# A change to a kernel

A Trainium2 kernel in raw Bass. Each change is traced through the code before it is run; then its result is given, and at the end why.

## The inputs

From the reference program:

~~~python
kernel_name = 'mk_lm_tower_d1_tok_ids256_r4_24edc1'
~~~

The reference program's inputs, by name, type and shape:

~~~text
x: int32 [64, 128]
fside_BS_t: float32 [64, 128]
L0_tok_weight: float32 [64, 256]
L0_attn_Wq: float32 [64, 512]
L0_attn_Wk: float32 [64, 512]
L0_attn_Wv: float32 [64, 512]
L0_attn_Wo: float32 [512, 64]
L0_ffn_router_w1: float32 [64, 32]
L0_ffn_router_b1: float32 [32]
L0_ffn_router_w2: float32 [32, 6]
L0_ffn_router_b2: float32 [6]
L0_ffn_expert_w1: float32 [6, 64, 64]
L0_ffn_expert_b1: float32 [6, 64]
L0_ffn_expert_w2: float32 [6, 64, 64]
L0_ffn_expert_b2: float32 [6, 64]
L0_ffn_expert_w3: float32 [6, 64, 64]
L0_ffn_expert_b3: float32 [6, 64]
~~~

## The kernel

This version passes the check below. Parts that the changes do not touch are left out, as marked.

~~~python
from contextlib import ExitStack
import concourse.bass as bass
from concourse import mybir
F32 = mybir.dt.float32
F32R = mybir.dt.float32r
BF16 = mybir.dt.bfloat16
I32 = mybir.dt.int32
ALU = mybir.AluOpType
ACT = mybir.ActivationFunctionType
AX = mybir.AxisListType
P = 128
D = 64
HEADS = 8
NV = 256
VK = NV // P
NB = 64
S = 128
E = 6
PAIRS = E // 2
EPS = 1e-5
SCALE = float(D) ** 0.5
CG = 8
NG = NV // CG
FB = 16
NF = D // FB
# ... lines 26 to 34 left out
HEAD_ORDER = (0, 2, 4, 6, 1, 3, 5, 7)
T_BANKS = (2, 3, 4, 0)
TB = 8
# ... lines 38 to 54 stand in the diff
        def sb(name, shape, dt=F32, where=ctx):
            return where.enter_context(nc.sbuf_tensor(name, shape, dt))
        PS = ctx.enter_context(nc.psum_tensor("PS", [P, 8, 512], F32))
        cst = sb("cst", [P, C_END])
        ident = cst[:, C_ID:C_ID + P]
        table = sb("table", [P, VK, D])
        xt_i = sb("xt_i", [P, NB], I32)
# ... lines 62 to 79 stand in the diff
        b3hi, b3lo = sb("b3hi", [D, D], F32R, att), sb("b3lo", [D, D], F32, att)
        b3t = sb("b3t", [D, 2, D], F32, att)
        selb2 = sb("selb2", [P, PAIRS, D], F32, att)
        lnt = sb("lnt", [P, 6, VK], F32, att)
        nT = sb("nT", [P, NV], F32, att)
        NDhi, NDlo = sb("NDhi", [P, NV], F32R, att), sb("NDlo", [P, NV], F32R, att)
        xt_f = sb("xt_f", [P, NB], F32, att)
        iota_b = sb("iota_b", [P, NV], BF16, att)
# ... lines 88 to 94 stand in the diff
        setup = ExitStack()
        xc0 = sb("xc0", [P, VK, D], F32, setup)
        sq0 = sb("sq0", [P, VK, D], F32, setup)
        nn0 = sb("nn0", [P, VK, 2, D], F32, setup)
# ... lines 99 to 106 left out
        TS = sb("TS", [P, NG, 2, CG, HEADS], F32R, setup)
        OHt = sb("OHt", [P, 2, OB, NV], BF16, setup)
        As = [sb(f"As{i}", [P, 4, NV], F32, setup) for i in range(2)]
# ... lines 110 to 133 stand in the diff
        WB = [sb(f"WB{i}", [P, PAIRS, TOK]) for i in range(RING)]
        GG = [sb(f"GG{i}", [D, HT]) for i in range(RING)]
        GP = sb("GP", [D, HT], F32R)
        H1 = [sb(f"H1{q}", [P, TOK]) for q in range(PAIRS)]
        H2g = [sb(f"H2g{q}", [P, TOK]) for q in range(PAIRS)]
        OT = sb("OT", [P, HT])
        Y = [sb(f"Y{i}", [P, TB, D]) for i in range(2)]
# ... lines 141 to 163 stand in the diff
        wb_ld = [sem(f"wb_ld{i}") for i in range(RING)]
        gg_ld = [sem(f"gg_ld{i}") for i in range(RING)]
        gg_zero, gp_hi, gp_ready = sem("gg_zero"), sem("gp_hi"), sem("gp_ready")
# ... lines 167 to 177 stand in the diff
            eng.wait_ge(gs_act, 2 * n + 2)
            eng.wait_ge(gs_dve, 2 * n + 2)
            if n == 0:
                eng.wait_ge(ah_dve, 4)
                eng.wait_ge(ah_pool, 4)
                eng.wait_ge(cnt_sb, 1)
                eng.wait_ge(vo_ready, 1)
            if half >= G2_RING and n % 2 == 0:
                eng.wait_ge(o_ps, 4 * ((half - G2_RING) // 2 + 1))
# ... lines 187 to 190 left out
        def unit_sent(eng, n):
            eng.wait_ge(sent_pool[n % GS_RING], 16 * POOL_DMAS * (n // GS_RING + 1))
# ... lines 193 to 196 left out
        def two_banks(b):
            return PS[:, b:b + 2, :].rearrange("p b n -> p (b n)")
        def l2_bank(q):
            return B_X if q == 2 else B_L2
# ... lines 201 to 211 left out
        def over(ap, n):
            return ap.unsqueeze(2).broadcast_to([ap.shape[0], ap.shape[1], n])
# ... lines 214 to 217 left out
        @block.sync
        def _(sp):
            sp.dma_start(table[:], tab.rearrange("(k p) d -> p k d", p=P)).then_inc(ld_tab, 16)
# ... lines 221 to 239 stand in the diff
            x_load(sp, 2)
            for i in range(STEPS + LAG):
                if i < STEPS:
                    if i + 3 < STEPS:
                        sp.wait_ge(oh_b, VK * (i + 2))
                        x_load(sp, i + 3)
                    sp.wait_ge(gt_sb, i + 1)
                    if i >= RING:
                        sp.wait_ge(wb_ld[i % RING], 32 * (i // RING))
                        sp.wait_ge(gg_ld[i % RING], 128 * (i // RING))
                    sp.dma_start(gate_dram[i % RING].rearrange("e (t k) -> t e k", k=S),
                                 GT[i % 2][:]).then_inc(gate_st[i % 2], 16)
                    sp.wait_ge(gate_st[i % 2], 16 * (i // 2 + 1))
                    if i >= RING:
                        sp.wait_ge(h2_sb, PAIRS * (i - RING + 1))
                        sp.wait_ge(gp_ready, i - RING + 1)
                    for e in range(2):
                        src = gate_dram[i % RING].rearrange("(q e) k -> e q k", e=2)[e:e + 1]
                        sp.dma_start(WB[i % RING][e * D:(e + 1) * D, :, :],
                                     src.broadcast_to([D, PAIRS, TOK])).then_inc(wb_ld[i % RING], 16)
                    if i == 0:
                        sp.wait_ge(gg_zero, RING)
                    for w in range(2):
                        for u in range(2):
                            for z in range(2):
# ... lines 265 to 267 left out
                                ).then_inc(gg_ld[i % RING], 16)
                if i >= LAG:
                    s = i - LAG
                    sp.wait_ge(y_sb, s + 1)
                    sp.dma_start(out[s * TB:(s + 1) * TB].rearrange("t p f -> p t f"),
                                 Y[s % 2][:]).then_inc(y_st[s % 2], 16)
            for i in range(2):
                sp.wait_ge(y_st[i], 16 * (STEPS // 2))
        @block.gpsimd
# ... lines 277 to 287 stand in the diff
            pool.wait_ge(const_ready, 2)
            pool.tensor_tensor(lnt[:, 3, :], lnt[:, 2, :], mhalf[:, 0:VK], ALU.pow).then_inc(ln0_pool, 1)
            for t in range(1, 8, 2):
                pool.wait_ge(ah_hi_act, t // 2 + 1)
                rows = slice(4 * t, 4 * t + 4)
                pool.tensor_tensor(AH[D:P, rows, :], As[t % 2][D:P], AH[D:P, rows, :].bitcast(F32),
                                   ALU.subtract).then_inc(ah_pool, 1)
            for n in range(UNITS):
                send_unit(pool, n, range(POOL_DMAS), sent_pool)
            pool.wait_ge(o_ps, NF * 4)
# ... lines 298 to 309 stand in the diff
                pool.wait_ge(r1_ok, i + 1)
                pool.tensor_tensor(r2[i % 2][:], r1[:], upper(r1[:]), ALU.subtract).then_inc(r2_ok, 1)
            def normalise(i):
# ... lines 313 to 323 stand in the diff
                if i + 1 < STEPS:
                    normalise(i + 1)
# ... lines 326 to 332 stand in the diff
                        .then_inc(gp_ready, 1)
                if i + 3 < STEPS:
                    cut(i + 3)
# ... lines 336 to 341 stand in the diff
            act.dma_start(b2_s[:], b2).then_inc(ld_b, 16)
            act.dma_start(b3_s[:], b3).then_inc(ld_b, 16)
            act.dma_start(W3s[:], w3.rearrange("(q p) o -> p q o", p=P)).then_inc(ld_w3, 16)
            act.wait_ge(wvo_ps, 1)
            for odd in range(2):
                act.activation(WVO[:, odd::2, :], PS[0:D, 5 + 2 * odd, 0:4 * D].rearrange("p (h o) -> p h o", o=D),
                               ACT.Copy).then_inc(wvo_sb, 1)
            act.wait_ge(nT_ps, 1)
            act.activation(nT[:], PS[:, 6, 0:NV], ACT.Copy).then_inc(nT_sb, 1)
# ... lines 351 to 354 left out
            for k in range(VK):
                act.wait_ge(vo_ps, k + 1)
                act.activation(VOs[:, k, :], PS[:, 6 + k, :], ACT.Copy).then_inc(vo_sb, 1)
# ... lines 358 to 376 left out
            def bd(n):
# ... lines 378 to 381 left out
                for c in range(BD_DVE, CG):
                    ins = act.activation(BD[n % BD_RING][:, :, :, c, :], vo_slice(n), ACT.Copy,
                                         scale=cst[:, C_MASK + c:C_MASK + c + 1])
                ins.then_inc(bd_act, 1)
            def o_evac(m):
# ... lines 387 to 389 left out
                act.activation(O1[m % 2][:], PS[:, B_O + m % 2, :], ACT.Copy).then_inc(o_sb, 1)
            bd(0)
            bd(1)
            for n in range(UNITS):
                if n >= GS_RING:
                    unit_sent(act, n - GS_RING)
                for j in (0, 2):
                    act.wait_ge(g_ps, 4 * n + j + 1)
                    act.activation(Gs[n % GS_RING][:, 2 * j:2 * j + 2, :].rearrange("p g a -> p (g a)"),
                                   PS[:, B_G + j, :], ACT.Copy).then_inc(gs_act, 1)
# ... lines 400 to 403 left out
            for m in range(4 * (NF - 1), 4 * NF):
                o_evac(m)
            def relu1(s, q):
# ... lines 407 to 413 stand in the diff
                    act.wait_ge(y_sb, i - H_RING + 1)
                act.activation(H2[i % H_RING][:].rearrange("p t f -> p (t f)"), PS[:, B_H, :], ACT.Copy)\
                   .then_inc(h_sb, 1)
            def gates_hi(s):
                act.wait_ge(gg_ld[s % RING], 128 * (s // RING + 1))
                if s >= 1:
                    act.wait_ge(l3_ps, s)
# ... lines 421 to 443 stand in the diff
                a, b, s, ahead = i < STEPS, i >= LAG, i - LAG, i + 1 < STEPS
                if ahead:
                    squares(i + 1)
# ... lines 447 to 471 stand in the diff
                    take_h(i + 2)
                if ahead:
                    rows_out(i + 1)
                if b:
                    act.wait_ge(l3_ps, s + 1)
                    act.activation(OT[:], PS[:, B_Y, :], ACT.Copy).then_inc(ot_sb, 1)
                if a:
# ... lines 479 to 481 left out
                    act.activation(GT[i % 2][:], PS[0:TB * E, B_L2, 0:P], ACT.Copy).then_inc(gt_sb, 1)
        @block.tensor
        def _(pe):
            pe.wait_ge(ld_v, 16)
            pe.wait_ge(ld_o, 16)
            for h in HEAD_ORDER:
                rows = slice(D * (h % 2), D * (h % 2) + D)
# ... lines 489 to 523 left out
            for x, h in enumerate(HEAD_ORDER):
                rows = slice(D * (h % 2), D * (h % 2) + D)
# ... lines 526 to 604 left out
            def gather(i):
                pe.wait_ge(oh_b, VK * (i + 1))
                pe.wait_ge(r2_ok, i + 1)
                if i == 0:
                    pe.wait_ge(h_tab, NF * 4 * VK)
# ... lines 610 to 612 left out
                for t in range(TB):
                    for k in range(VK):
                        for x, part in enumerate(parts):
                            ins = pe.matmul(PS[:, B_H, t * D:(t + 1) * D], OH[i % 2][:, k, t * S:(t + 1) * S],
                                            part[:, k, t * D:(t + 1) * D], start=(k == 0 and x == 0),
# ... lines 618 to 651 stand in the diff
                pe.wait_ge(gate_ready, i + 1)
                if i >= 1:
                    pe.wait_ge(gt_sb, i)
                if i >= LAG:
                    pe.wait_ge(h2_sb, PAIRS * (i - LAG + 1))
                pe.transpose(PS[0:TB * E, B_L2, 0:P], gate[:].rearrange("p t e -> p (t e)"), ident)\
                  .then_inc(gt_ps, 1)
# ... lines 659 to 669 stand in the diff
                if s == 0 and q == 0:
                    pe.wait_ge(ld_w2, 32)
# ... lines 672 to 683 stand in the diff
                if q == 0:
                    if s >= 1:
                        pe.wait_ge(y_sb, s)
                    if s + LAG < STEPS:
                        pe.wait_ge(rt_dve, RT * (s + LAG) + 1)
# ... lines 689 to 691 left out
                if q == PAIRS - 1:
                    pe.wait_ge(gp_ready, s + 1)
                    ins = pe.matmul(PS[:, B_Y, :], BB[:].rearrange("p u o -> p (u o)"), GP[:], start=False, stop=True,
                                    skip_group_check=True)
# ... lines 696 to 705 left out
            for i in range(STEPS + LAG):
                a, b, s, ahead = i < STEPS, i >= LAG, i - LAG, i + 1 < STEPS
# ... lines 708 to 734 left out
        def _(dve):
            dve.wait_ge(ld_tab, 16)
            dve.tensor_reduce(lnt[:, 0, :], table[:], AX.X, ALU.add).then_inc(ln0, 1)
            dve.wait_ge(ln0, 1)
            dve.scalar_tensor_tensor(out=xc0[:], in0=lnt[:, 0, :].unsqueeze(2).broadcast_to([P, VK, D]),
                                     scalar=-1.0 / D, in1=table[:], op0=ALU.mult, op1=ALU.add).then_inc(ln0, 1)
            dve.wait_ge(ln0, 2)
            dve.tensor_tensor(sq0[:], xc0[:], xc0[:], ALU.mult).then_inc(ln0, 1)
            dve.wait_ge(ln0, 3)
            dve.tensor_reduce(lnt[:, 1, :], sq0[:], AX.X, ALU.add).then_inc(ln0, 1)
            dve.wait_ge(ld_c, 16)
            dve.wait_ge(ld_x, 16)
            dve.tensor_copy(iota_b[:], cst[:, C_ROW:C_ROW + NV]).then_inc(x_f, 1)
            dve.tensor_copy(xt_f[:], xt_i[:]).then_inc(x_f, 1)
            dve.wait_ge(x_f, 2)
            def one_hots(a):
                if a >= 2:
                    dve.wait_ge(cnt_ps, a - 1)
                for b in range(OB):
                    ins = dve.tensor_scalar(OHt[:, a % 2, b, :], iota_b[:], xt_f[:, OB * a + b:OB * a + b + 1],
                                            None, ALU.is_equal)
# ... lines 756 to 761 stand in the diff
                                  ALU.mult).then_inc(ln0, 1)
            dve.wait_ge(nT_sb, 1)
            dve.tensor_copy(NDhi[:], nT[:]).then_inc(nd_hi, 1)
            dve.wait_ge(nd_hi, 1)
            dve.tensor_tensor(NDlo[:], nT[:], NDhi[:].bitcast(F32), ALU.subtract).then_inc(nd_lo, 1)
# ... lines 767 to 772 left out
            ins.then_inc(sel_dve, 1)
            dve.tensor_scalar(nb2_s[:], b2_s[:], -1.0, None, ALU.mult).then_inc(sel_dve, 1)
            for b in range(4):
                dve.wait_ge(t_hi, b + 1)
                v = head_pair(TS[D:P, :, 0], b)
                dve.tensor_tensor(v, PS[D:P, T_BANKS[b], :].rearrange("p (h g c) -> p h g c", h=2, c=CG),
                                  v.bitcast(F32), ALU.subtract).then_inc(t_lo, 1)
# ... lines 780 to 783 left out
            for t in range(8):
                if t % 2 == 0:
                    rows = slice(4 * t, 4 * t + 4)
# ... lines 787 to 810 left out
            def table_rows(m):
                fg, j = divmod(m, 4)
                dve.wait_ge(ot_ps, m + 1)
                for k in range(VK):
                    f0 = fg * FB + 2 * j
                    o = Htab[:, k].rearrange("p b (f2 u f) -> p f2 u f b", u=2, f=FB // 2)[:, fg, :, 2 * j:2 * j + 2, :]
                    e = table[:, k].rearrange("p (f2 u f) -> p f2 u f", u=2, f=FB // 2)[:, fg, :, 2 * j:2 * j + 2]
                    for f in range(2):
                        src = PS[:, B_OT + m % 2, (2 * f + k) * P:(2 * f + k + 1) * P].rearrange(
                            "p (u b) -> p u b", u=2)
                        ins = dve.scalar_tensor_tensor(
                            out=o[:, :, f, :], in0=src, scalar=0.0,
                            in1=e[:, :, f].unsqueeze(2).broadcast_to([P, 2, NB]), op0=ALU.max, op1=ALU.add)
                    ins.then_inc(h_tab, 1)
            def mixture_weights(n):
                if n == 0:
                    dve.wait_ge(bias_ps, 1)
# ... lines 828 to 850 stand in the diff
                        dve.scalar_tensor_tensor(out=BB[:, u, :], in0=b3lo[:],
                                                 scalar=cst[0:D, C_BM + 2 + u:C_BM + 3 + u], in1=b3t[:, u, :],
                                                 op0=ALU.mult, op1=ALU.add).then_inc(bias_dve, 1)
            bd(0)
            bd(1)
            for n in range(UNITS):
# ... lines 857 to 863 left out
                    bd(n + 2)
                mixture_weights(n)
# ... lines 866 to 873 stand in the diff
                    dve.wait_ge(h_ps, i - 1)
# ... lines 875 to 880 stand in the diff
                    dve.wait_ge(h_tab, NF * 4 * VK)
                else:
                    dve.wait_ge(h_ps, i)
                dve.tensor_tensor(r1[:], h, upper(h), ALU.subtract).then_inc(r1_ok, 1)
                dve.wait_ge(r1_ok, i + 1)
                dve.tensor_tensor(r2[i % 2][:], r1[:], upper(r1[:]), ALU.subtract).then_inc(r2_ok, 1)
            def centre(i):
                dve.wait_ge(h_sb, i + 1)
                dve.tensor_reduce(st[:, 0, :], H2[i % H_RING][:], AX.X, ALU.add).then_inc(ln_dve, 1)
                dve.wait_ge(ln_dve, 4 * i + 1)
                dve.scalar_tensor_tensor(out=xc[:], in0=over(st[:, 0, :], D), scalar=-1.0 / D,
                                         in1=H2[i % H_RING][:], op0=ALU.mult, op1=ALU.add).then_inc(ln_dve, 1)
            def variance(i):
                dve.wait_ge(ln_act, i + 1)
                dve.tensor_reduce(st[:, 1, :], sq[:], AX.X, ALU.add).then_inc(ln_dve, 1)
# ... lines 896 to 903 stand in the diff
                    dve.wait_ge(wb_ld[s % RING], 32 * (s // RING + 1))
                if s >= 1 and q == 0:
# ... lines 906 to 915 stand in the diff
                ins.then_inc(rt_dve, 1)
# ... lines 917 to 963 stand in the diff
                    dve.wait_ge(y_st[s % 2], 16 * (s // 2))
                dve.tensor_tensor(Y[s % 2][:].rearrange("p (u j) o -> p u j o", u=2),
# ... lines 966 to 973 stand in the diff
            cut(1)
            normalise(0)
            one_hot_ids(2)
            centre(1)
            cut(2)
            for i in range(STEPS + LAG):
# ... lines 980 to 987 stand in the diff
                    normalise(i + 1)
                if a:
# ... lines 990 to 1006 left out
def shape_constants():
# ... lines 1008 to 1014 left out
    for w in range(2):
        for u in range(2):
            for z in range(2):
                for e in range(E):
# ... lines 1019 to 1024 stand in the diff
                for i in range(CG):
                    c[:, C_ROW + k * P + home(r, m) + 4 * i] = k * P + (r * UG + m) * CG + i
    return c
def kernel(x, fside_BS_t, L0_tok_weight, L0_attn_Wq, L0_attn_Wk, L0_attn_Wv, L0_attn_Wo,
# ... lines 1029 to 1036 left out
                 for n, w in (("q", L0_attn_Wq), ("v", L0_attn_Wv))}
    wo = np.asarray(L0_attn_Wo).reshape(D, HEADS * D)
    b3_rows = np.zeros((D, D), np.asarray(L0_ffn_expert_b3).dtype)
# ... lines 1040 to 1046 stand in the diff
        "consts": shape_constants(),
        "tab": np.asarray(L0_tok_weight).T,
        "wk": np.asarray(L0_attn_Wk).reshape(D, D, HEADS).transpose(0, 2, 1).reshape(D, HEADS * D),
# ... lines 1050 to 1061 stand in the diff
        "b3": b3_rows,
    }
    nc = bacc.Bacc("TRN2", target_bir_lowering=False, num_devices=1)
    args = []
    for name in _NAMES:
        arrays[name] = np.ascontiguousarray(arrays[name])
        args.append(nc.dram_tensor(name, arrays[name].shape, mybir.dt.from_np(arrays[name].dtype),
                                   kind="ExternalInput").ap())
# ... lines 1070 to 1073 left out
~~~

## The check

Each version is built for the chip and then run in the instruction-level simulator with its race detector on. The run must end, and the outputs must be finite and agree with the reference within bounds. A version can fail by a data race, a semaphore race, a deadlock, NaN or inf, wrong values, a read of memory that it has not written, or a refusal by the build. The simulator fills memory that was never written with NaN and refuses most reads of bytes that still belong to an earlier tile.

## Change 1, to the kernel above

~~~diff
--- before.py
+++ after.py
@@ -38,17 +38,18 @@
 STEPS = NB // TB
 TOK = TB * S
 HT = TOK // 2
-RT = 18
+RT = 15
 LAG = 2
 RING = 4
 H_RING = 5
-C_ID, C_IOTA, C_MASK, C_SEL, C_BM, C_ROW, C_END = 0, 128, 130, 138, 138 + 192, 334, 334 + 256
+C_ID, C_IOTA, C_MASK, C_SEL, C_BM, C_TIE, C_ROW, C_END = 0, 128, 130, 138, 138 + 192, 334, 370, 370 + 256
 def home(r, m):
     return 64 * (m % 2) + 32 * r + m // 2
 def build(nc, x_flat, x_t, consts, tab, wk, wqt, wvt, wo, rw1, rb1, rw2, rb2,
           w1, b1, w2, b2, w3, b3, out):
     vo_dram = nc.dram_tensor("vo_scratch", (NV, HEADS, D), F32, kind="Internal").ap()
     gate_dram = nc.dram_tensor("gate_scratch", (RING, E, TOK), F32, kind="Internal").ap()
+    ids_dram = nc.dram_tensor("ids_scratch", (1, NB * S), BF16, kind="Internal").ap()
     with ExitStack() as ctx:
         def sem(name):
             return ctx.enter_context(nc.semaphore(name))
@@ -62,18 +63,18 @@
         Htab = sb("Htab", [P, VK, NB, D])
         rb1_s = sb("rb1_s", [P, 1])
         rb2_s = sb("rb2_s", [P, E])
-        R1hi, R1lo = sb("R1hi", [P, P], F32R), sb("R1lo", [P, P], F32R)
-        R2 = sb("R2", [P, E], F32R)
-        W1hi, W1lo = sb("W1hi", [P, E * D], F32R), sb("W1lo", [P, E * D], F32R)
-        b1_s, nb2_s = sb("b1_s", [P, PAIRS]), sb("nb2_s", [P, PAIRS])
-        W2s = sb("W2s", [P, PAIRS, P])
+        R1 = sb("R1", [P, D // 2])
+        R2 = sb("R2", [P, 4 * E])
+        W1s = sb("W1s", [P, E * D])
+        b1_s, nb2_s = sb("b1_s", [P, 2, PAIRS]), sb("nb2_s", [P, PAIRS])
+        W2s = sb("W2s", [P, PAIRS, 2, D])
         W3s = sb("W3s", [P, PAIRS, D])
         BB = sb("BB", [D, 2, D], F32R)
         mhalf = sb("mhalf", [P, TB])
+        xb = [sb(f"xb{i}", [P, TOK], BF16) for i in range(2)]
         att = ExitStack()
-        w1_raw = sb("w1_raw", [P, E * D], F32, att)
-        r1_raw = sb("r1_raw", [P, P], F32, att)
-        r2_raw = sb("r2_raw", [P, E], F32, att)
+        AH = sb("AH", [P, NG, NV], F32R, att)
+        ids_i, ids_b = sb("ids_i", [NB, S], I32, att), sb("ids_b", [NB, S], BF16, att)
         b2_s = sb("b2_s", [P, PAIRS], F32, att)
         b3_s = sb("b3_s", [D, D], F32, att)
         b3f = sb("b3f", [D, D], F32, att)
@@ -88,7 +89,6 @@
         ones_b = sb("ones_b", [P, 2], BF16, att)
         cnt = sb("cnt", [P, VK, NB], F32, att)
         VOp = sb("VOp", [P, 2, NG, D], F32R, att)
-        AH = sb("AH", [P, NG, NV], F32R, att)
         BD = [sb(f"BD{i}", [P, 2, UG, CG, FB], F32R, att) for i in range(BD_RING)]
         Gs = [sb(f"Gs{i}", [P, UG, NV], F32, att) for i in range(GS_RING)]
         O1 = [sb(f"O1{i}", [P, 512], F32, att) for i in range(2)]
@@ -110,24 +110,20 @@
         setup.close()
         G2 = [sb(f"G2{i}", [P, FB, NV], F32, att) for i in range(G2_RING)]
         att.close()
-        xb = [sb(f"xb{i}", [P, TOK], I32) for i in range(2)]
         OH = [sb(f"OH{i}", [P, VK, TOK], BF16) for i in range(2)]
         r1 = sb("r1", [P, VK, TB * D])
         r2 = [sb(f"r2{i}", [P, VK, TB * D], BF16) for i in range(2)]
         H2 = [sb(f"H2{i}", [P, TB, D]) for i in range(H_RING)]
         xc = sb("xc", [P, TB, D])
         sq = sb("sq", [P, TB, D])
-        nrm = sb("nrm", [P, TB, D])
-        NN = sb("NN", [P, TB, 2, D])
+        nrm = sb("nrm", [P, TB // 2, 2, D])
         st = sb("st", [P, 4, TB])
-        X2 = [sb(f"X2{i}", [P, TOK], F32R) for i in range(RING)]
-        RF = sb("RF", [P, TOK])
-        RH = sb("RH", [P, TOK], F32R)
+        X2 = [sb(f"X2{i}", [P, HT]) for i in range(RING)]
+        RH = sb("RH", [P, TOK // 4])
         lg = sb("lg", [P, TB, E])
-        cmp_ = sb("cmp", [P, TB, E, E])
+        lead, beats = sb("lead", [P, TB, E, E]), sb("beats", [P, TB, E, E])
         rank = sb("rank", [P, TB, E])
-        m0, m1, sg = (sb(n, [P, TB, E]) for n in ("m0", "m1", "sg"))
-        ex, ps_, g0, g1 = (sb(n, [P, TB, E]) for n in ("ex", "ps_", "g0", "g1"))
+        ex, second, g1, both = (sb(n, [P, TB, E]) for n in ("ex", "second", "g1", "both"))
         gate = sb("gate", [P, TB, E])
         rt = sb("rt", [P, 8, TB])
         GT = [sb(f"GT{i}", [TB * E, P]) for i in range(2)]
@@ -141,23 +137,23 @@
         ld_tab, ld_c, ld_x, ld_k, ld_q, ld_v, ld_o = (sem(n) for n in (
             "ld_tab", "ld_c", "ld_x", "ld_k", "ld_q", "ld_v", "ld_o"))
         ld_r, ld_w1, ld_b, ld_w2, ld_w3 = (sem(n) for n in ("ld_r", "ld_w1", "ld_b", "ld_w2", "ld_w3"))
-        ln0, ln0_pool, const_ready, nT_ps, nT_sb, nd_hi, nd_lo, x_f, w_hi = (sem(n) for n in (
-            "ln0", "ln0_pool", "const_ready", "nT_ps", "nT_sb", "nd_hi", "nd_lo", "x_f", "w_hi"))
+        ln0, ln0_pool, const_ready, nT_ps, nT_sb, nd_hi, nd_lo, x_f = (sem(n) for n in (
+            "ln0", "ln0_pool", "const_ready", "nT_ps", "nT_sb", "nd_hi", "nd_lo", "x_f"))
+        ld_ids, ids_ok, ids_st = sem("ld_ids"), sem("ids_ok"), sem("ids_st")
         k_ps, k_sb, t_ps, t_hi, t_lo, t_dup = (sem(n) for n in ("k_ps", "k_sb", "t_ps", "t_hi", "t_lo", "t_dup"))
         wvo_ps, wvo_sb, vo_ps, vo_sb, vo_st, vo_ld, vo_hi, vo_ready = (sem(n) for n in (
             "wvo_ps", "wvo_sb", "vo_ps", "vo_sb", "vo_st", "vo_ld", "vo_hi", "vo_ready"))
         oh_ready, cnt_ps, cnt_sb = sem("oh_ready"), sem("cnt_ps"), sem("cnt_sb")
         lg_ps, as_ready, ah_hi, ah_dve, ah_pool = (sem(n) for n in ("lg_ps", "as_ready", "ah_hi", "ah_dve", "ah_pool"))
         ah_hi_act = sem("ah_hi_act")
-        w_lo, bias_ps, sel_dve, bias_dve, w2_zero = (sem(n) for n in (
-            "w_lo", "bias_ps", "sel_dve", "bias_dve", "w2_zero"))
+        bias_ps, sel_dve, bias_dve = sem("bias_ps"), sem("sel_dve"), sem("bias_dve")
         bd_dve, bd_act, g_ps, gs_act, gs_dve = (sem(n) for n in ("bd_dve", "bd_act", "g_ps", "gs_act", "gs_dve"))
         sent_pool = [sem(f"sent_pool{i}") for i in range(GS_RING)]
         o_ps, o_sb, ot_ps, h_tab = (sem(n) for n in ("o_ps", "o_sb", "ot_ps", "h_tab"))
         x_ld = [sem(f"x_ld{i}") for i in range(2)]
         oh_b, r1_ok, r2_ok, h_ps, h_sb = (sem(n) for n in ("oh_b", "r1_ok", "r2_ok", "h_ps", "h_sb"))
-        ln_dve, ln_act, ln_pool, nn_hi, nn_ready = (sem(n) for n in ("ln_dve", "ln_act", "ln_pool", "nn_hi", "nn_ready"))
-        x_ps, x_sb, rh_ps, rf_sb, rh_hi, rh_ready = (sem(n) for n in ("x_ps", "x_sb", "rh_ps", "rf_sb", "rh_hi", "rh_ready"))
+        ln_dve, ln_act, ln_pool = sem("ln_dve"), sem("ln_act"), sem("ln_pool")
+        x_ps, x_sb, rh_ps, rh_sb = (sem(n) for n in ("x_ps", "x_sb", "rh_ps", "rh_sb"))
         rl_ps, rt_dve, ex_act, gate_ready, gt_ps, gt_sb = (sem(n) for n in (
             "rl_ps", "rt_dve", "ex_act", "gate_ready", "gt_ps", "gt_sb"))
         gate_st = [sem(f"gate_st{i}") for i in range(2)]
@@ -167,11 +163,10 @@
         l1_ps, h1_sb, l2_ps, h2_sb, l3_ps, ot_sb, y_ps, y_sb = (sem(n) for n in (
             "l1_ps", "h1_sb", "l2_ps", "h2_sb", "l3_ps", "ot_sb", "y_ps", "y_sb"))
         y_st = [sem(f"y_st{i}") for i in range(2)]
-        cmp_zero = sem("cmp_zero")
         B_G, B_O, B_OT = 0, 4, 6
         B_H, B_X, B_L1, B_L2, B_Y = 0, 1, 3, 5, 7
         def x_load(eng, i):
-            eng.dma_start(xb[i % 2][:], x_flat[:, i * TOK:(i + 1) * TOK].broadcast_to([P, TOK]))\
+            eng.dma_start(xb[i % 2][:], ids_dram[:, i * TOK:(i + 1) * TOK].broadcast_to([P, TOK]))\
                .then_inc(x_ld[i % 2], 16)
         def send_unit(eng, n, mine, done):
             half = n // 2
@@ -221,19 +216,20 @@
             sp.dma_start(cst[:], consts).then_inc(ld_c, 16)
             sp.dma_start(wk_s[:], wk.rearrange("d (q m) -> d q m", m=P)).then_inc(ld_k, 16)
             sp.dma_start(wqt_s[:], wqt.rearrange("(q p) d -> p q d", p=P)).then_inc(ld_q, 16)
-            sp.dma_start(r1_raw[:], rw1).then_inc(ld_r, 16)
-            sp.dma_start(r2_raw[:], rw2).then_inc(ld_r, 16)
+            sp.dma_start(R1[:], rw1).then_inc(ld_r, 16)
+            sp.dma_start(R2[:], rw2).then_inc(ld_r, 16)
             sp.dma_start(rb1_s[:], rb1).then_inc(ld_r, 16)
             sp.dma_start(rb2_s[:], rb2.broadcast_to([P, E])).then_inc(ld_r, 16)
-            sp.dma_start(w1_raw[:], w1).then_inc(ld_w1, 16)
+            sp.dma_start(W1s[:], w1).then_inc(ld_w1, 16)
+            sp.wait_ge(ids_ok, 1)
+            sp.dma_start(ids_dram.rearrange("o (b s) -> (o b) s", s=S), ids_b[:]).then_inc(ids_st, 16)
             sp.wait_ge(vo_sb, VK)
             sp.dma_start(vo_dram.rearrange("(k p) h f -> p k (h f)", p=P), VOs[:]).then_inc(vo_st, 16)
             sp.wait_ge(vo_st, 16)
             for u in range(2):
                 sp.dma_start(VOr[u * D:(u + 1) * D, :, :],
                              vo_dram.rearrange("(g c) h f -> (c h) g f", c=CG)).then_inc(vo_ld, 16)
-            sp.wait_ge(o_ps, NF * 4)
-            sp.wait_ge(h_tab, NF * 4 * VK)
+            sp.wait_ge(ids_st, 16)
             x_load(sp, 0)
             x_load(sp, 1)
             sp.wait_ge(oh_b, VK)
@@ -277,11 +273,9 @@
         def _(pool):
             pool.memset(mhalf[:], -0.5).then_inc(const_ready, 1)
             pool.memset(ones_b[:], 1.0).then_inc(const_ready, 1)
-            pool.memset(W2s[:], 0.0).then_inc(w2_zero, 1)
-            pool.wait_ge(w2_zero, 1)
-            for e in range(2):
-                pool.dma_start(W2s[e * D:(e + 1) * D, :, e * D:(e + 1) * D],
-                               w2.rearrange("(q e) h f -> e h q f", e=2)[e]).then_inc(ld_w2, 16)
+            for u in range(2):
+                pool.dma_start(W2s[u * D:(u + 1) * D].rearrange("h q e f -> h (q e) f"),
+                               w2.rearrange("e h f -> h e f")).then_inc(ld_w2, 16)
             pool.wait_ge(ln0, 4)
             pool.tensor_scalar(lnt[:, 2, :], lnt[:, 1, :], 1.0 / D, EPS, ALU.mult, ALU.add).then_inc(ln0_pool, 1)
             pool.wait_ge(ln0_pool, 1)
@@ -298,12 +292,12 @@
             pool.wait_ge(h_tab, NF * 4 * VK)
             for i in range(RING):
                 pool.memset(GG[i][:], 0.0).then_inc(gg_zero, 1)
-            pool.memset(cmp_[:], 0.0).then_inc(cmp_zero, 1)
             def cut(i):
                 h = table_of(i)
-                pool.wait_ge(nn_ready, i - 1)
                 if i - 3 >= LAG:
                     pool.wait_ge(gp_ready, i - 2 - LAG)
+                else:
+                    pool.wait_ge(ln_pool, 2 * (i - 1))
                 pool.wait_ge(h_ps, i)
                 pool.wait_ge(r2_ok, i)
                 pool.tensor_tensor(r1[:], h, upper(h), ALU.subtract).then_inc(r1_ok, 1)
@@ -313,11 +307,11 @@
                 pool.wait_ge(ln_dve, 4 * i + 3)
                 if i >= 1:
                     pool.wait_ge(r2_ok, min(i + 2, STEPS))
-                pool.tensor_scalar(st[:, 2, :], st[:, 1, :], 1.0 / D, EPS, ALU.mult, ALU.add).then_inc(ln_pool, 1)
+                if i - 2 >= LAG:
+                    pool.wait_ge(gp_ready, i - 1 - LAG)
+                pool.tensor_scalar(st[:, 2, :], st[:, 1, :], EPS, None, ALU.add).then_inc(ln_pool, 1)
                 pool.wait_ge(ln_pool, 2 * i + 1)
                 pool.tensor_tensor(st[:, 3, :], st[:, 2, :], mhalf[:], ALU.pow).then_inc(ln_pool, 1)
-                pool.wait_ge(nn_hi, i + 1)
-                pool.tensor_tensor(NN[:, :, 1, :], nrm[:], NN[:, :, 0, :], ALU.subtract).then_inc(nn_ready, 1)
             normalise(0)
             for i in range(STEPS + LAG):
                 s = i - LAG
@@ -326,7 +320,7 @@
                 if s >= 0:
                     pool.wait_ge(gp_hi, s + 1)
                     if i + 1 < STEPS:
-                        pool.wait_ge(nn_ready, i + 2)
+                        pool.wait_ge(ln_pool, 2 * (i + 2))
                     elif s >= 1:
                         pool.wait_ge(gp_ready, s)
                     pool.tensor_tensor(GP[32:D], GG[s % RING][32:D], GP[32:D].bitcast(F32), ALU.subtract)\
@@ -336,6 +330,7 @@
         @block.scalar
         def _(act):
             act.dma_start(xt_i[:], x_t).then_inc(ld_x, 16)
+            act.dma_start(ids_i[:], x_flat.rearrange("o (b s) -> (o b) s", s=S)).then_inc(ld_ids, 16)
             act.dma_start(wvt_s[:], wvt.rearrange("(q p) d -> p q d", p=P)).then_inc(ld_v, 16)
             act.dma_start(wo_s[:], wo.rearrange("p (h o) -> p h o", o=D)).then_inc(ld_o, 16)
             act.dma_start(b1_s[:], b1).then_inc(ld_b, 16)
@@ -407,7 +402,10 @@
                 act.wait_ge(l1_ps, PAIRS * s + q + 1)
                 if s >= 1:
                     act.wait_ge(l2_ps, PAIRS * (s - 1) + q + 1)
-                act.activation(H1[q][:], two_banks(B_L1), ACT.Relu, bias=b1_s[:, q:q + 1]).then_inc(h1_sb, 1)
+                for u in range(2):
+                    ins = act.activation(H1[q][:, u * HT:(u + 1) * HT], PS[:, B_L1 + u, :], ACT.Relu,
+                                         bias=b1_s[:, u, q:q + 1])
+                ins.then_inc(h1_sb, 1)
             def take_h(i):
                 act.wait_ge(h_ps, i + 1)
                 if i >= H_RING:
@@ -421,23 +419,16 @@
                 act.activation(GP[:], GG[s % RING][:], ACT.Copy).then_inc(gp_hi, 1)
             def squares(i):
                 act.wait_ge(ln_dve, 4 * i + 2)
-                act.activation(sq[:], xc[:], ACT.Square).then_inc(ln_act, 1)
-            def rows_hi(i):
-                act.wait_ge(ln_dve, 4 * i + 4)
-                if i >= 1:
-                    act.wait_ge(nn_ready, i)
-                    act.wait_ge(x_ps, 2 * i)
-                act.activation(NN[:, :, 0, :].bitcast(F32R), nrm[:], ACT.Copy).then_inc(nn_hi, 1)
+                act.activation(sq[:], xc[:], ACT.Square, scale=1.0 / SCALE).then_inc(ln_act, 1)
             def rows_out(i):
-                act.wait_ge(x_ps, 2 * i + 2)
+                act.wait_ge(x_ps, i + 1)
                 if i >= RING:
                     act.wait_ge(l1_ps, PAIRS * (i - RING + 1))
-                act.activation(X2[i % RING][:], two_banks(B_X), ACT.Copy).then_inc(x_sb, 1)
+                act.activation(X2[i % RING][:], PS[:, B_X, :], ACT.Copy).then_inc(x_sb, 1)
             act.wait_ge(ld_b, 48)
             act.wait_ge(ld_r, 64)
             take_h(0)
             squares(0)
-            rows_hi(0)
             take_h(1)
             rows_out(0)
             for i in range(STEPS + LAG):
@@ -447,25 +438,19 @@
                 if a:
                     act.wait_ge(rh_ps, i + 1)
                     if i >= 1:
-                        act.wait_ge(rh_ready, i)
-                    act.activation(RF[:], two_banks(B_X), ACT.Relu, bias=rb1_s[:, 0:1]).then_inc(rf_sb, 1)
-                    act.wait_ge(rf_sb, i + 1)
-                    if i >= 1:
                         act.wait_ge(rl_ps, i)
-                    act.activation(RH[:], RF[:], ACT.Copy).then_inc(rh_hi, 1)
+                    act.activation(RH[:], PS[:, B_X + 1, 0:TOK // 4], ACT.Relu, bias=rb1_s[:, 0:1]).then_inc(rh_sb, 1)
                 if b:
                     relu1(s, 1)
                     gates_hi(s)
                 if a:
-                    act.wait_ge(rt_dve, RT * i + 3)
+                    act.wait_ge(rt_dve, RT * i + 4)
                     act.activation(ex[:], ex[:], ACT.Exp).then_inc(ex_act, 1)
                 if b:
                     relu1(s, 2)
-                if ahead:
-                    rows_hi(i + 1)
                 if a:
-                    act.wait_ge(rt_dve, RT * i + 13)
-                    act.activation(rt[:, 4, :], rt[:, 3, :], ACT.Exp, scale=-1.0).then_inc(ex_act, 1)
+                    act.wait_ge(rt_dve, RT * i + 11)
+                    act.activation(rt[:, 5, :], rt[:, 4, :], ACT.Exp).then_inc(ex_act, 1)
                 if 0 <= s + 1 < STEPS:
                     relu1(s + 1, 0)
                 if i + 2 < STEPS:
@@ -618,34 +603,32 @@
                                             stop=(k == 1 and x == 2))
                 ins.then_inc(h_ps, 1)
             def turn_rows(i):
-                pe.wait_ge(nn_hi, i + 1)
+                pe.wait_ge(ln_dve, 4 * i + 4)
                 if i > LAG:
                     pe.wait_ge(h2_sb, PAIRS * (i - LAG))
-                pe.wait_ge(nn_ready, i + 1)
-                if i >= 1:
-                    pe.wait_ge(rf_sb, i)
-                for t in range(TB):
-                    ins = pe.transpose(PS[:, B_X + t // 4, (t % 4) * P:(t % 4 + 1) * P],
-                                       NN[:, t].rearrange("p u d -> p (u d)"), ident)
-                    if t % 4 == 3:
-                        ins.then_inc(x_ps, 1)
+                for j in range(TB // 2):
+                    ins = pe.transpose(PS[:, B_X, j * P:(j + 1) * P], nrm[:, j].rearrange("p u d -> p (u d)"), ident)
+                ins.then_inc(x_ps, 1)
             def hidden(i):
                 pe.wait_ge(x_sb, i + 1)
                 if i == 0:
-                    pe.wait_ge(w_lo, 4)
-                for part, w in enumerate((R1hi, R1lo)):
-                    for u in range(2):
-                        ins = pe.matmul(PS[:, B_X + u, :], w[:], X2[i % RING][:, u * HT:(u + 1) * HT],
-                                        start=(part == 0), stop=(part == 1), skip_group_check=True)
+                    pe.wait_ge(ld_r, 64)
+                if i >= 1:
+                    pe.wait_ge(rh_sb, i)
+                for j in range(4):
+                    rows = slice(j // 2 * D, j // 2 * D + D)
+                    ins = pe.matmul(PS[32 * j:32 * j + 32, B_X + 1, 0:TOK // 4], R1[rows, :],
+                                    X2[i % RING][rows, j % 2 * (HT // 2):(j % 2 + 1) * (HT // 2)],
+                                    start=True, stop=True, skip_group_check=True)
                 ins.then_inc(rh_ps, 1)
             def router(i):
-                pe.wait_ge(rh_ready, i + 1)
+                pe.wait_ge(rh_sb, i + 1)
                 if i > LAG:
                     pe.wait_ge(y_sb, i - LAG)
                 elif i >= 1:
                     pe.wait_ge(rt_dve, RT * (i - 1) + 1)
-                for t in range(TB):
-                    ins = pe.matmul(PS[:, B_Y, t * E:(t + 1) * E], RH[:, t * P:(t + 1) * P], R2[:],
+                for c in range(2):
+                    ins = pe.matmul(PS[:, B_Y, c * 4 * E:(c + 1) * 4 * E], RH[:, c * P:(c + 1) * P], R2[:],
                                     start=True, stop=True)
                 ins.then_inc(rl_ps, 1)
             def turn_gates(i):
@@ -659,11 +642,12 @@
             def layer1(s, q):
                 if PAIRS * s + q >= 1:
                     pe.wait_ge(h1_sb, PAIRS * s + q)
-                for part, w in enumerate((W1hi, W1lo)):
-                    for u in range(2):
-                        ins = pe.matmul(PS[:, B_L1 + u, :], w[:, q * P:(q + 1) * P],
-                                        X2[s % RING][:, u * HT:(u + 1) * HT], start=(part == 0), stop=(part == 1),
-                                        skip_group_check=True)
+                if s == 0 and q == 0:
+                    pe.wait_ge(ld_w1, 16)
+                for u in range(2):
+                    rows = slice(u * D, (u + 1) * D)
+                    ins = pe.matmul(PS[:, B_L1 + u, :], W1s[rows, q * P:(q + 1) * P], X2[s % RING][rows, :],
+                                    start=True, stop=True)
                 ins.then_inc(l1_ps, 1)
             def layer2(s, q):
                 pe.wait_ge(h1_sb, PAIRS * s + q + 1)
@@ -672,12 +656,13 @@
                 if q == 0:
                     pe.wait_ge(gt_sb, min(s + LAG, STEPS))
                 if q == 2:
-                    pe.wait_ge(rf_sb, min(s + LAG + 1, STEPS))
+                    pe.wait_ge(rh_sb, min(s + LAG + 1, STEPS))
                 elif PAIRS * s + q >= 1:
                     pe.wait_ge(h2_sb, PAIRS * s + q)
-                for u in range(2):
-                    ins = pe.matmul(PS[:, l2_bank(q) + u, :], W2s[:, q, :], H1[q][:, u * HT:(u + 1) * HT],
-                                    start=True, stop=True)
+                for u, e in ((0, 0), (0, 1), (1, 1), (1, 0)):
+                    rows = slice((u ^ e) * D, (u ^ e) * D + D)
+                    ins = pe.matmul(PS[e * D:(e + 1) * D, l2_bank(q) + u, :], W2s[rows, q, e, :],
+                                    H1[q][rows, u * HT:(u + 1) * HT], start=True, stop=True, skip_group_check=True)
                 ins.then_inc(l2_ps, 1)
             def layer3(s, q):
                 pe.wait_ge(h2_sb, PAIRS * s + q + 1)
@@ -756,6 +741,8 @@
                 ins.then_inc(oh_ready, 1)
             one_hots(0)
             one_hots(1)
+            dve.wait_ge(ld_ids, 16)
+            dve.tensor_copy(ids_b[:], ids_i[:]).then_inc(ids_ok, 1)
             dve.wait_ge(ln0_pool, 2)
             for u in range(2):
                 dve.tensor_tensor(nn0[:, :, u, :], xc0[:], lnt[:, 3, :].unsqueeze(2).broadcast_to([P, VK, D]),
@@ -828,23 +815,12 @@
                     dve.tensor_tensor(b3f[:], PS[0:D, 6, 0:D], b3_s[:], ALU.add).then_inc(bias_dve, 1)
                     dve.wait_ge(bias_dve, 1)
                     dve.tensor_copy(b3hi[:], b3f[:]).then_inc(bias_dve, 1)
-                    dve.wait_ge(ld_r, 64)
-                    dve.tensor_copy(R1hi[:], r1_raw[:]).then_inc(w_hi, 1)
-                    dve.tensor_copy(R2[:], r2_raw[:]).then_inc(w_hi, 1)
-                    dve.wait_ge(ld_w1, 16)
-                    dve.tensor_copy(W1hi[:], w1_raw[:]).then_inc(w_hi, 1)
                 if n == 1:
                     dve.wait_ge(bias_dve, 2)
                     dve.tensor_tensor(b3lo[:], b3f[:], b3hi[:].bitcast(F32), ALU.subtract).then_inc(bias_dve, 1)
                     for u in range(2):
                         dve.tensor_scalar(b3t[:, u, :], b3hi[:].bitcast(F32), cst[0:D, C_BM + u:C_BM + u + 1], None,
                                           ALU.mult).then_inc(bias_dve, 1)
-                    dve.wait_ge(w_hi, 3)
-                    dve.tensor_tensor(R1lo[:], r1_raw[:], R1hi[:].bitcast(F32), ALU.subtract).then_inc(w_lo, 1)
-                    for r in (32, 96):
-                        dve.tensor_tensor(R2[r:r + 32], r2_raw[r:r + 32], R2[r:r + 32].bitcast(F32), ALU.subtract)\
-                           .then_inc(w_lo, 1)
-                    dve.tensor_tensor(W1lo[:], w1_raw[:], W1hi[:].bitcast(F32), ALU.subtract).then_inc(w_lo, 1)
                 if n == 2:
                     dve.wait_ge(bias_dve, 5)
                     for u in range(2):
@@ -866,8 +842,6 @@
                 for m in contraction_after(n):
                     if m >= 1:
                         table_rows(m - 1)
-            for m in range(4 * (NF - 1) - 1, 4 * NF):
-                table_rows(m)
             def one_hot_ids(i):
                 dve.wait_ge(x_ld[i % 2], 16 * (i // 2 + 1))
                 if i >= 2:
@@ -875,6 +849,10 @@
                 for k in range(VK):
                     dve.tensor_scalar(OH[i % 2][:, k, :], xb[i % 2][:], cst[:, C_IOTA + k:C_IOTA + k + 1], None,
                                       ALU.is_equal).then_inc(oh_b, 1)
+            one_hot_ids(0)
+            one_hot_ids(1)
+            for m in range(4 * (NF - 1) - 1, 4 * NF):
+                table_rows(m)
             def cut(i):
                 h = table_of(i)
                 if i == 0:
@@ -896,8 +874,10 @@
             def normalise(i):
                 dve.wait_ge(ln_pool, 2 * i + 2)
                 if i >= 1:
-                    dve.wait_ge(nn_ready, i)
-                dve.tensor_tensor(nrm[:], xc[:], over(st[:, 3, :], D), ALU.mult).then_inc(ln_dve, 1)
+                    dve.wait_ge(x_ps, i)
+                dve.tensor_tensor(nrm[:].rearrange("p j u d -> p u j d"), xc[:].rearrange("p (u j) d -> p u j d", u=2),
+                                  over(st[:, 3, :], D).rearrange("p (u j) d -> p u j d", u=2), ALU.mult)\
+                   .then_inc(ln_dve, 1)
             def gate2(s, q):
                 dve.wait_ge(l2_ps, PAIRS * s + q + 1)
                 if q == 0:
@@ -906,10 +886,6 @@
                     dve.wait_ge(l3_ps, s)
                 dve.scalar_tensor_tensor(out=H2g[q][:], in0=two_banks(l2_bank(q)), scalar=nb2_s[:, q:q + 1],
                                          in1=WB[s % RING][:, q, :], op0=ALU.max, op1=ALU.mult).then_inc(h2_sb, 1)
-            def hidden_lo(i):
-                dve.wait_ge(rh_hi, i + 1)
-                dve.tensor_tensor(RH[D:P, :], RF[D:P, :], RH[D:P, :].bitcast(F32), ALU.subtract)\
-                   .then_inc(rh_ready, 1)
             def count_it(ins):
                 ins.then_inc(rt_dve, 1)
             def then(ins, n):
@@ -917,47 +893,42 @@
                 dve.wait_ge(rt_dve, n)
             def rank_experts(i):
                 n = RT * i
-                if i == 0:
-                    dve.wait_ge(cmp_zero, 1)
                 dve.wait_ge(rl_ps, i + 1)
-                then(dve.tensor_tensor(lg[:], PS[:, B_Y, 0:TB * E].rearrange("p (t e) -> p t e", e=E),
-                                       rb2_s[:].unsqueeze(1).broadcast_to([P, TB, E]), ALU.add), n + 1)
+                then(dve.tensor_tensor(lg[:].rearrange("p (j c) e -> p j c e", c=2),
+                                       PS[:, B_Y, 0:TB * E].rearrange("p (c j e) -> p j c e", c=2, e=E),
+                                       rb2_s[:].unsqueeze(1).unsqueeze(1).broadcast_to([P, TB // 2, 2, E]),
+                                       ALU.add), n + 1)
                 count_it(dve.tensor_reduce(rt[:, 0, :], lg[:], AX.X, ALU.max))
-                for e in range(E):
-                    if e == 2:
-                        dve.wait_ge(rt_dve, n + 2)
-                        count_it(dve.tensor_tensor(ex[:], lg[:], over(rt[:, 0, :], E), ALU.subtract))
-                    if e > 0:
-                        last = dve.tensor_tensor(cmp_[:, :, e, 0:e], lg[:, :, 0:e], over(lg[:, :, e], e), ALU.is_ge)
-                    if e < E - 1:
-                        last = dve.tensor_tensor(cmp_[:, :, e, e + 1:E], lg[:, :, e + 1:E],
-                                                 over(lg[:, :, e], E - 1 - e), ALU.is_gt)
-                then(last, n + 4)
-                then(dve.tensor_reduce(rank[:], cmp_[:], AX.X, ALU.add), n + 5)
-                count_it(dve.tensor_scalar(m0[:], rank[:], 0.0, None, ALU.is_equal))
-                then(dve.tensor_scalar(m1[:], rank[:], 1.0, None, ALU.is_equal), n + 7)
-                count_it(dve.tensor_tensor(sg[:], m0[:], m1[:], ALU.subtract))
+                then(dve.tensor_tensor(lead[:], lg[:].unsqueeze(2).broadcast_to([P, TB, E, E]),
+                                       lg[:].unsqueeze(3).broadcast_to([P, TB, E, E]), ALU.subtract), n + 3)
+                count_it(dve.tensor_tensor(ex[:], lg[:], over(rt[:, 0, :], E), ALU.subtract))
+                then(dve.tensor_tensor(beats[:], lead[:],
+                                       cst[:, C_TIE:C_TIE + E * E].rearrange("p (e f) -> p e f", f=E).unsqueeze(1)
+                                       .broadcast_to([P, TB, E, E]), ALU.is_ge), n + 5)
+                count_it(dve.tensor_reduce(rank[:], beats[:], AX.X, ALU.add))
             def two_best(i):
                 n = RT * i
                 dve.wait_ge(ex_act, 2 * i + 1)
-                dve.wait_ge(rt_dve, n + 8)
-                count_it(dve.tensor_reduce(rt[:, 1, :], ex[:], AX.X, ALU.add))
-                then(dve.tensor_tensor(ps_[:], ex[:], sg[:], ALU.mult), n + 10)
-                count_it(dve.tensor_reduce(rt[:, 2, :], ps_[:], AX.X, ALU.add))
-                then(dve.reciprocal(rt[:, 5, :], rt[:, 1, :]), n + 12)
-                count_it(dve.tensor_tensor(rt[:, 3, :], rt[:, 2, :], rt[:, 5, :], ALU.mult))
+                dve.wait_ge(rt_dve, n + 6)
+                count_it(dve.scalar_tensor_tensor(out=second[:], in0=rank[:], scalar=1.0, in1=ex[:],
+                                                  op0=ALU.is_equal, op1=ALU.mult))
+                then(dve.tensor_reduce(rt[:, 1, :], ex[:], AX.X, ALU.add), n + 8)
+                count_it(dve.tensor_reduce(rt[:, 3, :], second[:], AX.X, ALU.add))
+                then(dve.reciprocal(rt[:, 2, :], rt[:, 1, :]), n + 10)
+                count_it(dve.scalar_tensor_tensor(out=rt[:, 4, :], in0=rt[:, 3, :], scalar=-1.0, in1=rt[:, 2, :],
+                                                  op0=ALU.add, op1=ALU.mult))
             def gates(i):
                 n = RT * i
                 dve.wait_ge(ex_act, 2 * i + 2)
-                then(dve.tensor_scalar(rt[:, 6, :], rt[:, 4, :], 1.0, None, ALU.add), n + 14)
-                then(dve.reciprocal(rt[:, 7, :], rt[:, 6, :]), n + 15)
-                count_it(dve.tensor_tensor(rt[:, 5, :], rt[:, 4, :], rt[:, 7, :], ALU.mult))
-                count_it(dve.tensor_tensor(g0[:], m0[:], over(rt[:, 7, :], E), ALU.mult))
-                dve.wait_ge(rt_dve, n + 16)
-                then(dve.tensor_tensor(g1[:], m1[:], over(rt[:, 5, :], E), ALU.mult), n + 18)
+                count_it(dve.scalar_tensor_tensor(out=g1[:], in0=rank[:], scalar=1.0, in1=over(rt[:, 5, :], E),
+                                                  op0=ALU.is_equal, op1=ALU.mult))
+                then(dve.tensor_scalar(rt[:, 6, :], rt[:, 5, :], 1.0, None, ALU.add), n + 13)
+                count_it(dve.reciprocal(rt[:, 7, :], rt[:, 6, :]))
+                then(dve.scalar_tensor_tensor(out=both[:], in0=rank[:], scalar=0.0, in1=g1[:],
+                                              op0=ALU.is_equal, op1=ALU.add), n + 15)
                 if i >= 1:
                     dve.wait_ge(gt_ps, i)
-                dve.tensor_tensor(gate[:], g0[:], g1[:], ALU.add).then_inc(gate_ready, 1)
+                dve.tensor_tensor(gate[:], both[:], over(rt[:, 7, :], E), ALU.mult).then_inc(gate_ready, 1)
             def result(s):
                 dve.wait_ge(y_ps, s + 1)
                 if s >= 2:
@@ -966,8 +937,6 @@
                                   PS[:, B_Y, :].rearrange("p (j u o) -> p u j o", u=2, o=D),
                                   H2[s % H_RING][:].rearrange("p (u j) o -> p u j o", u=2), ALU.add).then_inc(y_sb, 1)
             cut(0)
-            one_hot_ids(0)
-            one_hot_ids(1)
             dve.wait_ge(sel_dve, 2)
             centre(0)
             variance(0)
@@ -980,8 +949,6 @@
                 a, b, s, ahead = i < STEPS, i >= LAG, i - LAG, i + 1 < STEPS
                 if ahead:
                     variance(i + 1)
-                if a:
-                    hidden_lo(i)
                 if b:
                     gate2(s, 0)
                 if ahead:
@@ -1019,6 +986,9 @@
                     row = 32 * w + 12 * u + 6 * z + e
                     c[(e % 2) * D:(e % 2 + 1) * D, C_SEL + (e // 2) * D + row] = 1
                     c[row, C_BM + 2 * z + u] = 1
+    for e in range(E):
+        for f in range(E):
+            c[:, C_TIE + e * E + f] = 0.0 if f < e else 1.2e-38 if f > e else 3e38
     for k in range(VK):
         for r in range(2):
             for m in range(UG):
@@ -1040,7 +1010,12 @@
     for w in range(2):
         for k in range(4):
             b3_rows[32 * w + 6 * k:32 * w + 6 * k + E] = np.asarray(L0_ffn_expert_b3)
-    w1 = np.asarray(L0_ffn_expert_w1).transpose(1, 0, 2).reshape(D, E * D)
+    w1 = np.asarray(L0_ffn_expert_w1).transpose(1, 0, 2)
+    b1 = np.asarray(L0_ffn_expert_b1)
+    swapped = [e ^ 1 for e in range(E)]
+    rw2 = np.zeros((P, 4 * E), np.asarray(L0_ffn_router_w2).dtype)
+    for j in range(4):
+        rw2[32 * j:32 * j + 32, j * E:(j + 1) * E] = np.asarray(L0_ffn_router_w2)
     arrays = {
         "x_flat": x.reshape(1, NB * S),
         "x_t": x.T,
@@ -1050,12 +1025,12 @@
         "wqt": np.concatenate([head_rows["q"]] * 2, axis=1),
         "wvt": head_rows["v"],
         "wo": np.concatenate([wo, wo]),
-        "rw1": np.tile(np.asarray(L0_ffn_router_w1), (2, 4)),
+        "rw1": np.tile(np.asarray(L0_ffn_router_w1), (2, 1)),
         "rb1": np.tile(np.asarray(L0_ffn_router_b1), 4).reshape(P, 1),
-        "rw2": np.tile(np.asarray(L0_ffn_router_w2), (4, 1)),
+        "rw2": rw2,
         "rb2": np.asarray(L0_ffn_router_b2).reshape(1, E),
-        "w1": np.concatenate([w1, w1]),
-        "b1": np.asarray(L0_ffn_expert_b1).reshape(PAIRS, P).T,
+        "w1": np.concatenate([w1, w1[:, swapped]]).reshape(P, E * D),
+        "b1": np.stack([b1.reshape(PAIRS, P), b1[swapped].reshape(PAIRS, P)]).transpose(2, 0, 1),
         "w2": np.asarray(L0_ffn_expert_w2),
         "b2": np.asarray(L0_ffn_expert_b2).reshape(PAIRS, P).T,
         "w3": np.asarray(L0_ffn_expert_w3).reshape(E * D, D),
~~~

### Trace

1. Inventory, in the diff's order.
   - Constants: RT 18 to 15; C_TIE inserts 36 columns in `cst`; `ids_dram` is new.
   - Weights: R1, R2, W1s, W2s and b1_s become F32 with new shapes. `xb` becomes BF16 and moves ahead of `att`. AH becomes the first `att` tile, followed by ids_i and ids_b.
   - Post-att tiles: NN and RF go; X2 is [P,512], RH [P,256], nrm [P,4,2,D]; lead and beats are new.
   - Semaphores: w_hi, w_lo, nn_*, rf_sb, rh_hi, rh_ready, cmp_zero and w2_zero go; ld_ids, ids_ok, ids_st and rh_sb arrive.
   - SP: ids store, and x_load without the o_ps/h_tab waits. Pool: W2 load, cut, normalise. ACT: relu1, squares, rows_out, RH, exp waits. PE: turn_rows, hidden, router, layer1, layer2. DVE: early one-hots, normalise, the routing chain. Host arrays are re-laid.

2. Space. The base gains 144 (cst) + 72 (R2) + 12 (b1_s) + 4096 (xb) and loses 896 (R1) + 1536 (W1): +1892 B. `att` loses 2072 and gains 768: −1304 B. Net is about +588 B. The total cannot be formed because lines 99 to 106 are left out. The post-att set shrinks by far more.

3. Ids path. ACT loads ids_i; DVE waits `ld_ids` 16 and copies to BF16, exact for ids up to 255. SP waits `ids_ok` 1, stores, then waits `ids_st` 16 before `x_load(sp, 0)`. A completed semaphore is what the Trainium skill's DMA page requires for a DMA reading what another wrote. Could SP's early wait hang? Before ids_ok DVE needs ld_tab, ld_c, ld_x and ld_ids in the printed lines, all issued earlier; one_hots(0) and (1) skip the cnt_ps wait. It moves on.

4. `xb` reuse: x_load(2) overwrites xb[0] after `oh_b` >= 2, when both one-hots of step 0 are written. x_load(i+3) waits oh_b 2(i+2), covering one-hot i+1, the last reader of that slot. Closed.

5. Does one_hot_ids(0), now before the last table_rows, write into live memory? OH is the first post-att tile: 2 × 4096 B at the offset of AH, 32768 B. So only AH is hit. AH feeds the g_ps matmuls. DVE takes two G copies per unit, since send_unit waits `gs_dve` at 2n+2, and ACT takes j = 0 and 2. DVE then has j = 1 and 3, and the last implies g_ps 64, every AH read. The DVE copy lines are left out, but that count fits. Both one-hots stay inside AH.

6. Other overlays: r1 (from 8192), r2, H2, xc, sq and nrm end at 32768, still within AH; st falls on ids_i, dead since ids_st, which x_ld implies. cut(0) keeps `h_tab`, Pool waits o_ps and h_tab, and ACT's take_h follows h_ps. Nothing else starts early.

7. Layer norm. squares scales by 1/8, so the sum of 64 squares is the mean; Pool adds EPS only. ln_dve still gives 4 per step, so `4 * i + 4` is the normalise result. nrm reuse waits `x_ps` i, one increment per step on the last of four transposes. nrm[:, j, u] holds token t = 4u + j, so X2 row half u, column 128j + s, is that token.

8. Pool waits. Trip i = 0: normalise(1) brings ln_pool to 4; cut(3) waits 2·2 = 4. Trip 3: normalise(4) waits gp_ready 1, given at trip 2 with s = 0; cut(6) waits gp_ready 6−2−2 = 2, given this trip by s = 1. Trip 7 has no normalise, s = 5 waits gp_ready 5, already reached. No self-wait remains unmet.

9. PSUM banks 1 and 2. With rf_sb's wait gone, can turn_rows(i) overwrite bank 1 before rows_out(i−1) read it? The old wait needed hidden(i−1) to precede it in PE order, and hidden waits `x_sb` i. That covers it. hidden writes bank 2 after `rh_sb` i, and layer2(s−1, 2)'s evacuation was waited for by turn_rows through `h2_sb`. layer2 q = 2 waits rh_sb s+3, which implies hidden(s+2) and its x_sb. The last trip uses min with STEPS = 8.

10. hidden places four [32,256] outputs at partitions 32j of bank 2, from row tiles 0 and 64. The PSUM page says collisions between row tiles were measured per bank and quadrant; these four quadrants differ. layer2's order is (row 0, col 0, bank u=0), (64, 64, u=0), (0, 64, u=1), (64, 0, u=1): the two writes into either bank lie in different quadrants. layer1 uses separate banks. Every group is start and stop, so cleared bits hurt nothing.

11. Expert layout. In half u = 1 the swapped W1 puts expert 2q+1 on rows 0–63. b1_s[:, 1] is swapped alike: stack [2,3,128], transposed to [128,2,3]. layer2 takes rows (u^e)·64, which hold expert 2q+e, and W2s[rows, q, e] has w2 in both halves. Output goes to rows e·64, matching nb2 and WB. Two W2 DMAs make ld_w2 32; PE waits `ld_w1` 16 and `ld_r` 64.

12. Router. Row block j of RH holds tokens 2j + c at column 128c + s. R2 is block diagonal, so output c has (j, e), and lg reads "(c j e)" into t = 2j + c. B_Y still hands over at rt_dve n+1. RH reuse waits rl_ps i.

13. Counts: lg 1, max 2, lead 3, ex 4, beats 5, rank 6, second 7, sum 8, rt3 9, reciprocal 10, rt4 11, g1 12, rt6 13, rt7 14, both 15. ACT waits 4 and 11, which match, as does RT = 15. Each reader follows a wait: rt3 reads second after 8, rt4 follows 10, both follows 13, gate follows 15.

14. Values. lead[e,f] = lg[f] − lg[e]; thresholds 0 for f < e, 1.2e-38 for f > e, and 3e38 on the diagonal give the old tie rule. The best ex is 1, so (second − 1)/sum is p1 − p0; gates are 1 and exp of that over their sum, as before. Operands have at most three free dimensions, as `result` already uses. All bytes of beats are written, so cmp's memset is not missed.

15. Same-engine reuse: rt[:, 7] of step i+1 overwrites what gate(i) reads. The PE loop body is left out; router(i+1) behind turn_gates(i), which waits gate_ready, would order it, many DVE instructions later. The removed g0/g1 had the same exposure.

16. No fault stands. The riskiest new access is OH written over AH before the last table rows; the G copies complete before it, with `x_ld` behind ids_st for its input. Left-out PE loop lines and the unseen space total keep some doubt. The forecast is that the version passes.

Verdict before the run: it passes the check (chance of passing: 82 in 100).

### Result

The version passed the check. It also gave the right result on a Trainium2 chip.

## Why change 1 passed

A near version failed with a data race:

~~~text
RaceCondition: Single-core race (core 0)
READ(ex) without proper synchronization with prior op WRITE(ex) which is DVE instruction #303, but this READ is only synchronized with DVE instructions through #302.
Prior Instruction I-3184 : DVE TensorTensor wait:S[rt_dve]>=3 out=[dt.float32@ex_set:[[48, 128], [1, 48]]] in=[dt.float32@lg_set:[[48, 128], [1, 48]], dt.float32@rt_set:[[64, 128], [1, 8], [0, 6]]] op=AluOpType.subtract  update:S[rt_dve]++1
Current Instruction I-753 : ACT Activation wait:S[rt_dve]>=3 out=[dt.float32@ex_set:[[48, 128], [1, 48]]] in=[dt.float32@ex_set:[[48, 128], [1, 48]], 0, 1, 0] func=ActivationFunctionType.Exp  update:S[ex_act]++1
~~~

From that version to this one:

~~~diff
--- before.py
+++ after.py
@@ -297,4 +297,6 @@
                 if i - 3 >= LAG:
                     pool.wait_ge(gp_ready, i - 2 - LAG)
+                else:
+                    pool.wait_ge(ln_pool, 2 * (i - 1))
                 pool.wait_ge(h_ps, i)
                 pool.wait_ge(r2_ok, i)
@@ -304,4 +306,8 @@
             def normalise(i):
                 pool.wait_ge(ln_dve, 4 * i + 3)
+                if i >= 1:
+                    pool.wait_ge(r2_ok, min(i + 2, STEPS))
+                if i - 2 >= LAG:
+                    pool.wait_ge(gp_ready, i - 1 - LAG)
                 pool.tensor_scalar(st[:, 2, :], st[:, 1, :], EPS, None, ALU.add).then_inc(ln_pool, 1)
                 pool.wait_ge(ln_pool, 2 * i + 1)
@@ -314,4 +320,8 @@
                 if s >= 0:
                     pool.wait_ge(gp_hi, s + 1)
+                    if i + 1 < STEPS:
+                        pool.wait_ge(ln_pool, 2 * (i + 2))
+                    elif s >= 1:
+                        pool.wait_ge(gp_ready, s)
                     pool.tensor_tensor(GP[32:D], GG[s % RING][32:D], GP[32:D].bitcast(F32), ALU.subtract)\
                         .then_inc(gp_ready, 1)
@@ -435,5 +445,5 @@
                     gates_hi(s)
                 if a:
-                    act.wait_ge(rt_dve, RT * i + 3)
+                    act.wait_ge(rt_dve, RT * i + 4)
                     act.activation(ex[:], ex[:], ACT.Exp).then_inc(ex_act, 1)
                 if b:
~~~

The place that could most easily break is the in-place Exp on `ex`. The change puts the `lead` subtraction third in the count and the `ex` subtraction fourth: `lg` 1, `max` 2, `lead` 3, `ex` 4. This version therefore waits `act.wait_ge(rt_dve, RT * i + 4)`, which only the increment of the `ex` write can complete.

The near version still waited for `RT * i + 3`. Its message names the pair. DVE I-3184 is the subtract, which itself waits `S[rt_dve]>=3`, writes `ex_set` and then adds 1. ACT I-753 is the Exp, released at the same `>=3`. The ACT read was thus synchronized only through DVE #302, while the write is #303. The code and message fit trip 0, where RT * 0 + 3 = 3. The other lines that differ are Pool waits; neither instruction of the message is on Pool.

In the kernel before the change, a wait for 3 was right: the `ex` subtraction gave the third increment, just after `dve.wait_ge(rt_dve, n + 2)`, and the rank comparison gave the fourth.

The rule is the Trainium skill's architecture page: engines run in parallel and synchronize only through semaphores. That the wait misses the writer comes from the code and message. The near version on a chip: not run; a stale or half-written `ex` is possible there.

The trace in hindsight. Step 13 decided it: it recounts 15 increments and finds "ACT waits 4 and 11, which match", which is the point where the near version failed.

Step 16 named OH over AH as the riskiest access; the near run points to `ex` instead.

Step 14 is false in "give the old tie rule": with f > e a positive difference below 1.2e-38 counted under `is_gt` and does not reach the new threshold. Two smaller slips: in step 1, `W2s` and `b1_s` were F32 already and `W1s` keeps the shape [P, E*D] of `W1hi`; in step 15, only `g0` is removed, since `g1` stays.

Steps 5, 9 and 15 lean on left-out lines: the DVE G copies and the PE loop order. The passing run settles, for the simulator, those orders and the space total left open in step 2. The chip's right result is reported separately.

To carry over. When a change inserts or reorders counted instructions on one engine, recount which increment belongs to the producer and check every other engine's wait constant against it, not only the per-step total.
